# Semaphore waits across the attention and expert pipeline: waits at count zero removed, the output-buffer handshake re-based, and the first expert-down wait dropped

A Trainium2 kernel in raw Bass, reviewed for correctness before it was run.

## The reference

~~~python
import numpy as np
import jax
import jax.numpy as jnp
def _softmax(x, axis=-1):
    return jax.nn.softmax(x, axis=axis)
def _gelu(x):
    return jax.nn.gelu(x, approximate=True)
def _silu(x):
    return jax.nn.silu(x)
def _sigmoid(x):
    return jax.nn.sigmoid(x)
def _layernorm(x, axis=-1, eps=1e-05):
    m = jnp.mean(x, axis=axis, keepdims=True)
    v = jnp.var(x, axis=axis, keepdims=True)
    return (x - m) / jnp.sqrt(v + eps)
def _scatter_add(tgt, idx, src, axis=0):
    return tgt.at[idx].add(src)
def _segment_sum(src, seg, n):
    return jax.ops.segment_sum(src, seg, n)
kernel_name = 'mk_adaln_attn_ffn_d1_seqx_r8_04c0f9'
def setup_inputs(seed: int=0):
    np.random.seed(seed)
    _w = jnp.asarray
    def _rec_inputs():
        import jax
        import jax.numpy as jnp
        _rk = jax.random.key(seed)
        x = -0.0003929 + 0.9999 * jax.random.normal(jax.random.fold_in(_rk, 1), (8, 128, 128), jnp.float32)
        _lenS = 128 - jax.random.randint(jax.random.fold_in(_rk, 7), (8,), 0, max(1, 128 // 4) + 1, jnp.int32)
        _lenS2 = 128 - jax.random.randint(jax.random.fold_in(_rk, 8), (8,), 0, max(1, 128 // 4) + 1, jnp.int32)
        itok_B_0_63 = jax.random.randint(jax.random.fold_in(_rk, 11), (8,), 0, 64, jnp.int32)
        condB_zX = jax.random.uniform(jax.random.fold_in(_rk, 12), (8,), jnp.float32, 0.0, 0.983423)
        condB_zY = jax.random.uniform(jax.random.fold_in(_rk, 13), (8,), jnp.float32, 0.0, 0.979075)
        condB_zR = jax.random.uniform(jax.random.fold_in(_rk, 14), (8,), jnp.float32, 0.0, 0.9968)
        return (x, itok_B_0_63, condB_zX, condB_zY, condB_zR)
    x, itok_B_0_63, condB_zX, condB_zY, condB_zR = _rec_inputs()
    def _L0_cond_setup():
        import jax, jax.numpy as jnp
        import numpy as np
        NUM_CATEGORIES = 64
        INPUT_DIM = 128
        HIDDEN_DIM = 128
        B = 32
        S = 64
        key = jax.random.key(seed)
        kx, kc, kw = jax.random.split(key, 3)
        x = jax.random.normal(kx, (B, S, INPUT_DIM), dtype=jnp.float32)
        cat_ids = jax.random.randint(kc, (B,), 0, NUM_CATEGORIES, dtype=jnp.int32)
        W = 0.02 * jax.random.normal(kw, (NUM_CATEGORIES, INPUT_DIM, HIDDEN_DIM), dtype=jnp.float32)
        b = jnp.zeros((NUM_CATEGORIES, HIDDEN_DIM), dtype=jnp.float32)
        return {'x': x, 'cat_ids': cat_ids, 'W': W, 'b': b}
    _L0_cond_all = _L0_cond_setup()
    _L0_cond_in = {k: v for k, v in _L0_cond_all.items() if k in ('W', 'b')}
    del _L0_cond_all
    def _L0_attn_setup():
        import jax, jax.numpy as jnp
        import numpy as np
        import math
        D_MODEL = 128
        N_HEADS = 16
        D_HEAD = D_MODEL // N_HEADS
        LSR_RANK = 32
        B, T = (4, 256)
        key = jax.random.key(seed)
        ks = jax.random.split(key, 11)
        s = 1.0 / math.sqrt(D_MODEL)
        x = jax.random.normal(ks[0], (B, T, D_MODEL), dtype=jnp.float32)
        Wq = jax.random.uniform(ks[1], (D_MODEL, D_MODEL), minval=-s, maxval=s)
        bq = jax.random.uniform(ks[2], (D_MODEL,), minval=-s, maxval=s)
        Wk = jax.random.uniform(ks[3], (D_MODEL, D_MODEL), minval=-s, maxval=s)
        bk = jax.random.uniform(ks[4], (D_MODEL,), minval=-s, maxval=s)
        Wv = jax.random.uniform(ks[5], (D_MODEL, D_MODEL), minval=-s, maxval=s)
        bv = jax.random.uniform(ks[6], (D_MODEL,), minval=-s, maxval=s)
        Wo = jax.random.uniform(ks[7], (D_MODEL, D_MODEL), minval=-s, maxval=s)
        bo = jax.random.uniform(ks[8], (D_MODEL,), minval=-s, maxval=s)
        Wq_lsr = jax.random.normal(ks[9], (N_HEADS, D_HEAD, LSR_RANK)) / math.sqrt(D_HEAD)
        Wk_lsr = jax.random.normal(ks[10], (N_HEADS, D_HEAD, LSR_RANK)) / math.sqrt(D_HEAD)
        return {'x': x, 'Wq': Wq, 'bq': bq, 'Wk': Wk, 'bk': bk, 'Wv': Wv, 'bv': bv, 'Wo': Wo, 'bo': bo, 'Wq_lsr': Wq_lsr, 'Wk_lsr': Wk_lsr}
    _L0_attn_all = _L0_attn_setup()
    _L0_attn_in = {k: v for k, v in _L0_attn_all.items() if k in ('Wq', 'bq', 'Wk', 'bk', 'Wv', 'bv', 'Wo', 'bo', 'Wq_lsr', 'Wk_lsr')}
    del _L0_attn_all
    def _L0_cond2_setup():
        import jax, jax.numpy as jnp
        import numpy as np
        key = jax.random.key(seed)
        k1, k2, k3, k4 = jax.random.split(key, 4)
        B, H, W = (64, 128, 128)
        return {'y': jax.random.uniform(k1, (B, H, W), dtype=jnp.float32), 'zX': jax.random.uniform(k2, (B, 1), dtype=jnp.float32), 'zY': jax.random.uniform(k3, (B, 1), dtype=jnp.float32), 'zR': jax.random.uniform(k4, (B, 1), dtype=jnp.float32), 'dx': 1, 'dy': 1}
    _L0_cond2_all = _L0_cond2_setup()
    _L0_cond2_in = {k: v for k, v in _L0_cond2_all.items() if k in ()}
    del _L0_cond2_all
    def _L0_ffn_setup():
        import jax, jax.numpy as jnp
        import numpy as np
        E = 8
        TOP_K = 2
        D = 128
        H = 2 * D
        key = jax.random.key(seed)
        k0, k1, k2, k3, k4 = jax.random.split(key, 5)
        scale = 0.02
        x = jax.random.normal(k0, (4, 256, D), dtype=jnp.float32)
        Wg = jax.random.normal(k1, (D, E), dtype=jnp.float32) * scale
        W1 = jax.random.normal(k2, (E, D, H), dtype=jnp.float32) * scale
        W2 = jax.random.normal(k3, (E, D, H), dtype=jnp.float32) * scale
        W3 = jax.random.normal(k4, (E, H, D), dtype=jnp.float32) * scale
        return {'x': x, 'Wg': Wg, 'W1': W1, 'W2': W2, 'W3': W3}
    _L0_ffn_all = _L0_ffn_setup()
    _L0_ffn_in = {k: v for k, v in _L0_ffn_all.items() if k in ('Wg', 'W1', 'W2', 'W3')}
    del _L0_ffn_all
    return {'x': x, 'itok_B_0_63': itok_B_0_63, 'condB_zX': condB_zX, 'condB_zY': condB_zY, 'condB_zR': condB_zR, 'L0_cond_W': _L0_cond_in['W'], 'L0_cond_b': _L0_cond_in['b'], 'L0_attn_Wq': _L0_attn_in['Wq'], 'L0_attn_bq': _L0_attn_in['bq'], 'L0_attn_Wk': _L0_attn_in['Wk'], 'L0_attn_bk': _L0_attn_in['bk'], 'L0_attn_Wv': _L0_attn_in['Wv'], 'L0_attn_bv': _L0_attn_in['bv'], 'L0_attn_Wo': _L0_attn_in['Wo'], 'L0_attn_bo': _L0_attn_in['bo'], 'L0_attn_Wq_lsr': _L0_attn_in['Wq_lsr'], 'L0_attn_Wk_lsr': _L0_attn_in['Wk_lsr'], 'L0_ffn_Wg': _L0_ffn_in['Wg'], 'L0_ffn_W1': _L0_ffn_in['W1'], 'L0_ffn_W2': _L0_ffn_in['W2'], 'L0_ffn_W3': _L0_ffn_in['W3']}
def reference(x, itok_B_0_63, condB_zX, condB_zY, condB_zR, L0_cond_W, L0_cond_b, L0_attn_Wq, L0_attn_bq, L0_attn_Wk, L0_attn_bk, L0_attn_Wv, L0_attn_bv, L0_attn_Wo, L0_attn_bo, L0_attn_Wq_lsr, L0_attn_Wk_lsr, L0_ffn_Wg, L0_ffn_W1, L0_ffn_W2, L0_ffn_W3):
    import jax
    import jax.numpy as jnp
    def _L0_cond_ref(x, cat_ids, W, b):
        import jax, jax.numpy as jnp
        import numpy as np
        NUM_CATEGORIES = 64
        INPUT_DIM = 128
        HIDDEN_DIM = 128
        B = 32
        S = 64
        selected_W = W[cat_ids]
        selected_b = b[cat_ids]
        out = jnp.einsum('bsd,bdh->bsh', x, selected_W) + selected_b[:, None, :]
        return out
    def _L0_attn_ref(x, Wq, bq, Wk, bk, Wv, bv, Wo, bo, Wq_lsr, Wk_lsr):
        import jax, jax.numpy as jnp
        import numpy as np
        import math
        D_MODEL = 128
        N_HEADS = 16
        D_HEAD = D_MODEL // N_HEADS
        LSR_RANK = 32
        B, T = (4, 256)
        Bq, Tq, _ = x.shape
        def split_heads(y):
            return y.reshape(Bq, Tq, N_HEADS, D_HEAD).transpose(0, 2, 1, 3)
        q = split_heads(x @ Wq.T + bq)
        k = split_heads(x @ Wk.T + bk)
        v = split_heads(x @ Wv.T + bv)
        q_lr = jnp.einsum('bhtd,hdr->bhtr', q, Wq_lsr)
        k_lr = jnp.einsum('bhtd,hdr->bhtr', k, Wk_lsr)
        scale = 1.0 / math.sqrt(max(LSR_RANK, 1))
        scores = jnp.einsum('bhir,bhjr->bhij', q_lr, k_lr) * scale
        causal_mask = jnp.triu(jnp.ones((Tq, Tq), dtype=bool), k=1)
        scores = jnp.where(causal_mask, jnp.float32(-jnp.inf), scores)
        attn = jax.nn.softmax(scores, axis=-1)
        y = jnp.einsum('bhij,bhjd->bhid', attn, v)
        y = y.transpose(0, 2, 1, 3).reshape(Bq, Tq, D_MODEL)
        return y @ Wo.T + bo
    def _L0_cond2_ref(y, zX, zY, zR, dx, dy):
        import jax, jax.numpy as jnp
        import numpy as np
        yp_x = jnp.pad(y, ((0, 0), (0, 0), (1, 1)), mode='reflect')
        lap_x = (yp_x[:, :, :-2] - 2.0 * y + yp_x[:, :, 2:]) / (dx * dx)
        yp_y = jnp.pad(y, ((0, 0), (1, 1), (0, 0)), mode='reflect')
        lap_y = (yp_y[:, :-2, :] - 2.0 * y + yp_y[:, 2:, :]) / (dy * dy)
        du_dt = zX[:, :, None] * lap_x + zY[:, :, None] * lap_y + zR[:, :, None] * y * (1.0 - y)
        return du_dt
    def _L0_ffn_ref(x, Wg, W1, W2, W3):
        import jax, jax.numpy as jnp
        import numpy as np
        E = 8
        TOP_K = 2
        D = 128
        H = 2 * D
        logits = jnp.einsum('bsd,de->bse', x, Wg)
        top_vals, top_idx = jax.lax.top_k(logits, TOP_K)
        probs = jax.nn.softmax(top_vals, axis=-1)
        onehot = jax.nn.one_hot(top_idx, E, dtype=x.dtype)
        weights = jnp.einsum('bsk,bske->bse', probs, onehot)
        out = jnp.zeros_like(x)
        for e in range(E):
            u = jnp.einsum('bsd,dh->bsh', x, W1[e])
            v = jnp.einsum('bsd,dh->bsh', x, W2[e])
            h = u * jax.nn.sigmoid(u) * v
            y = jnp.einsum('bsh,hd->bsd', h, W3[e])
            out = out + y * weights[..., e][..., None]
        return out
    x = x + _L0_attn_ref(_L0_cond_ref(x, itok_B_0_63, L0_cond_W, L0_cond_b), L0_attn_Wq, L0_attn_bq, L0_attn_Wk, L0_attn_bk, L0_attn_Wv, L0_attn_bv, L0_attn_Wo, L0_attn_bo, L0_attn_Wq_lsr, L0_attn_Wk_lsr)
    x = x + _L0_ffn_ref(_L0_cond2_ref(x, condB_zX[:, None], condB_zY[:, None], condB_zR[:, None], 1, 1), L0_ffn_Wg, L0_ffn_W1, L0_ffn_W2, L0_ffn_W3)
    return x
_drawn_inputs = setup_inputs
def setup_inputs(seed=0):
    import zlib
    import numpy as np
    out = dict(_drawn_inputs(seed))
    spreads = {'L0_cond_b': (0.0, 0.1)}
    factors = {'condB_zX': 2.922,
     'condB_zY': 4.148,
     'L0_cond_W': 3.619,
     'L0_attn_Wq': 8.0,
     'L0_attn_bq': 8.0,
     'L0_attn_Wk': 8.0,
     'L0_attn_bk': 8.0,
     'L0_attn_Wq_lsr': 8.0,
     'L0_attn_Wk_lsr': 8.0}
    for name, (base, spread) in spreads.items():
        noise = np.random.default_rng([zlib.crc32(name.encode()), seed]).standard_normal(out[name].shape)
        drawn = base * np.exp(spread * noise) if base else spread * noise
        out[name] = jnp.asarray(drawn.astype(out[name].dtype))
    for name, factor in factors.items():
        out[name] = (out[name] * factor).astype(out[name].dtype)
    return out
~~~

## The kernel before

This version passed the check below.

Parts that the change does not touch are left out, as marked.

~~~python
import concourse.bass as bass
from concourse import mybir
from contextlib import ExitStack
def adaln_attention_reaction_moe(
    nc: bass.Bass,
    x: bass.AP,
    category: bass.AP,
    coef_x: bass.AP,
    coef_y: bass.AP,
    coef_r: bass.AP,
    cond_w: bass.AP,
    cond_b: bass.AP,
    wq: bass.AP,
    bq: bass.AP,
    wk: bass.AP,
    bk: bass.AP,
    wv: bass.AP,
    bv: bass.AP,
    wo: bass.AP,
    bo: bass.AP,
    wq_lsr: bass.AP,
    wk_lsr: bass.AP,
# ... lines 23 to 27 left out
):
# ... lines 29 to 33 left out
    ALU = mybir.AluOpType
    ACT = mybir.ActivationFunctionType
    AX = mybir.AxisListType.X
    B, T, D = x.shape
    CATS = cond_w.shape[0]
    H, DH, RANK = wq_lsr.shape
    E, _, HID = w1.shape
    PAIRS = B // 2
    HALF = B // 2
    QR = 4
    QC = H // QR
    SLOTS = 2 * E
    GROUPS = 2 * QR
    SCALE = float(RANK) ** -0.5
    MASKED = -1e30
    assert D == T == H * DH == 128 and HID == 256 and B == 8 and QC == 4
    ctx = ExitStack()
    with ctx:
        def sb(name, shape, dt=F32):
            return ctx.enter_context(nc.sbuf_tensor(name, shape, dt))
        def pb(name):
            return ctx.enter_context(nc.psum_tensor(name, [128, 512], F32))
        def sem(name):
            return ctx.enter_context(nc.semaphore(name))
# ... lines 58 to 89 left out
        w12_lo = sb("w12_lo", [D, 2, E, HID], F32R)
        coef = sb("coef", [T, PAIRS, 4, 2])
        xT = sb("xT", [D, B, T])
        hT = sb("hT", [D, B, T])
        qk_all = sb("qk_all", [128, PAIRS, 2, 2 * T])
        v_all = sb("v_all", [T, PAIRS, 2, D])
        xbo_all = sb("xbo_all", [T, PAIRS, 2, D])
        qk = sb("qk", [128, 2, 2, T])
        k_head = sb("k_head", [128, 2, QR, QC, T])
# ... lines 99 to 129 left out
        acc = sb("acc", [T, 2, D])
        result = sb("result", [T, 2, D])
        ps_uv = [pb("ps_uv0"), pb("ps_uv1")]
        ps_s = [pb("ps_s0"), pb("ps_s1")]
# ... lines 134 to 173 left out
        hT_mm = sem("hT_mm")
        hT_cp = sem("hT_cp")
        q_mm = sem("q_mm")
        q_cp = sem("q_cp")
        k_mm = sem("k_mm")
        k_cp = sem("k_cp")
        v_mm = sem("v_mm")
        v_cp = sem("v_cp")
        qk_staged = sem("qk_staged")
        v_staged = sem("v_staged")
        k_masked = sem("k_masked")
        s_done = sem("s_done")
        max_done = sem("max_done")
        exp_done = sem("exp_done")
        pT_done = sem("pT_done")
        pT_cp = sem("pT_cp")
        av_done = sem("av_done")
        yraw_cp = sem("yraw_cp")
        inv_done = sem("inv_done")
# ... lines 193 to 201 left out
        coef_staged = sem("coef_staged")
        react_done = sem("react_done")
        rx_done = sem("rx_done")
        dup_done = sem("dup_done")
# ... lines 206 to 210 left out
        lg_mm = sem("lg_mm")
        top_done = sem("top_done")
        index_done = sem("index_done")
        index_f = sem("index_f")
# ... lines 215 to 218 left out
        gap_tanh = sem("gap_tanh")
        uv_done = sem("uv_done")
        tanh_done = sem("tanh_done")
        silu_done = sem("silu_done")
        hid_done = sem("hid_done")
        y_done = sem("y_done")
        acc_done = sem("acc_done")
        out_done = sem("out_done")
        block = ctx.enter_context(nc.Block())
        @block.sync
        def _(sp):
            sp.dma_start(cat_row[:, :], category.rearrange("(a b) -> a b", a=1)).then_inc(in_cat, 16)
            sp.dma_start(x_nat[:, 0:HALF, :], x[0:HALF].rearrange("b t d -> t b d")).then_inc(in_x[0], 16)
            sp.wait_ge(in_cat, 16)
            for b in range(B):
                cat = sp.value_load(cat_row[0:1, b:b + 1], min_val=0, max_val=CATS - 1)
                sp.dma_start(cond_w_sb[:, b, :], cond_w[bass.ds(cat, 1), :, :].rearrange("a d h -> (a d) h"))\
                  .then_inc(in_cond_w[b], 16)
            sp.dma_start(x_nat[:, HALF:B, :], x[HALF:B].rearrange("b t d -> t b d")).then_inc(in_x[1], 16)
            for i, w in enumerate((w1, w2)):
                sp.dma_start(w12_nat[:, i, :, :], w.rearrange("e d h -> d e h")).then_inc(in_w12[i], 16)
            sp.dma_start(w3_sb[:, :, :, :], w3.rearrange("e (c h) d -> h e c d", c=2)).then_inc(in_w3, 16)
            with sp.Fori(0, PAIRS) as f:
                sp.wait_ge(acc_done, E * f + E)
                sp.dma_start(out[bass.ds(2 * f, 2)].rearrange("b t d -> t b d"), result[:, :, :])\
                  .then_inc(out_done, 16)
            sp.wait_ge(out_done, 16 * PAIRS)
        @block.gpsimd
        def _(pool):
            pool.memset(ident[:, :], 0.0).then_inc(c_id, 1)
            pool.memset(causal_b[:, :, :], 0.0).then_inc(c_causal, 1)
            pool.memset(head_rows[:, :], 1.0).then_inc(c_heads, 1)
            pool.memset(stencil[:, :], 0.0).then_inc(c_stencil, 1)
            pool.iota(part_i[:, :], pattern=[[0, 1]], base=0, channel_multiplier=1).then_inc(c_iota, 1)
            pool.iota(expert_i[:, :], pattern=[[1, E]], base=0, channel_multiplier=0).then_inc(c_iota, 1)
            pool.wait_ge(c_id, 1)
            pool.affine_select(out=ident[:, :], in_=ident[:, :], compare_op=ALU.not_equal, fill=1.0,
                               base=0, pattern=[[-1, 128]], channel_multiplier=1).then_inc(c_id, 1)
            pool.wait_ge(c_heads, 1)
            pool.affine_select(out=head_rows[:, :], in_=head_rows[:, :], compare_op=ALU.is_ge, fill=0.0,
                               base=0, pattern=[[-DH, H]], channel_multiplier=1).then_inc(c_heads, 1)
            pool.wait_ge(c_heads, 2)
            pool.affine_select(out=head_rows[:, :], in_=head_rows[:, :], compare_op=ALU.is_ge, fill=0.0,
                               base=DH - 1, pattern=[[DH, H]], channel_multiplier=-1).then_inc(c_heads, 1)
            pool.wait_ge(c_causal, 1)
            pool.affine_select(out=causal_b[:, :, :], in_=causal_b[:, :, :], compare_op=ALU.is_ge, fill=MASKED,
                               base=0, pattern=[[0, QC], [-1, T]], channel_multiplier=1).then_inc(c_causal, 1)
            for n, (first, size, base, value) in enumerate(
                    [(0, T, 0, -2.0), (0, T, 1, 1.0), (0, T, -1, 1.0), (0, 1, -1, 2.0), (T - 1, 1, 2 - T, 2.0)]):
# ... lines 268 to 296 left out
            mask_keys(range(QR))
            with pool.Fori(0, PAIRS - 1) as f:
                sides(f + 1)
                mask_keys(range(QR))
        @block.scalar
        def _(act):
# ... lines 303 to 317 left out
            def exps(p, g):
                G = GROUPS * p + g
                act.wait_ge(max_done, G + 1)
                if g >= 2 or not isinstance(p, int):
                    act.wait_ge(pT_done, G - 1)
                for c in range(QC):
# ... lines 324 to 327 left out
            def copy_probsT(p, g):
                G = GROUPS * p + g
                act.wait_ge(pT_done, G + 1)
                if g >= 2 or not isinstance(p, int):
                    act.wait_ge(av_done, G - 1)
                nc.scalar.activation(probsT[:, g % 2, :, :], ps_t[:, :].rearrange("j (c i) -> j c i", c=QC), ACT.Copy)\
                    .then_inc(pT_cp, 1)
            def copy_yT(p):
                act.wait_ge(yT_mm, p + 1)
                nc.scalar.activation(yT[:, :, :], ps_m[:, 0:2 * T].rearrange("h (b i) -> h b i", b=2), ACT.Identity,
                                     bias=cols_in[:, 2:3]).then_inc(yT_cp, 1)
            def reaction(p):
                act.wait_ge(x1_done, p + 1)
                act.wait_ge(coef_staged, p + 1)
                for b in range(2):
                    last = nc.scalar.activation(react[:, b, :], x1[:, b, 1:D + 1], ACT.Identity,
                                                scale=coef_p[:, 2, b:b + 1], bias=coef_p[:, 3, b:b + 1])
                last.then_inc(react_done, 1)
            def copy_duT(p):
                act.wait_ge(duT_mm, p + 1)
                nc.scalar.activation(duT[:, :, :], ps_m[:, 0:2 * T].rearrange("d (b s) -> d b s", b=2), ACT.Copy)\
                    .then_inc(duT_cp, 1)
            def tanh_slot(f, s):
                act.wait_ge(uv_done, SLOTS * f + s + 1)
                nc.scalar.activation(tanh_u[:, s % 2, :], ps_uv[s % 2][:, 0:2 * T], ACT.Tanh, scale=0.5)\
                    .then_inc(tanh_done, 1)
# ... lines 354 to 360 left out
            def copy_q(half):
                act.wait_ge(q_mm, half + 1)
                nc.scalar.activation(qk_all[:, 2 * half:2 * half + 2, 0, :],
                                     ps_y[0][:, :].rearrange("h (p t) -> h p t", p=2), ACT.Identity,
                                     bias=cols_in[:, 0:1]).then_inc(q_cp, 1)
            def copy_v(half):
                act.wait_ge(v_mm, half + 1)
# ... lines 368 to 383 left out
            fill = {0: [lambda: copy_xT(1)], 2: [lambda: copy_q(1)], 3: [lambda: copy_v(1), lambda: round_w12(0)],
                    4: [lambda: round_w12(1)], 5: [lambda: round_w12(2)], 6: [lambda: round_w12(3)]}
            for g in range(GROUPS + 1):
                if g < GROUPS:
                    exps(0, g)
                if g >= 1:
# ... lines 390 to 394 left out
            copy_duT(0)
            with act.Fori(0, PAIRS - 1) as f:
                for s in range(SLOTS):
                    tanh_slot(f, s)
                    if s < GROUPS:
                        exps(f + 1, s)
                    if 1 <= s <= GROUPS:
                        copy_probsT(f + 1, s - 1)
                    if s == 0:
                        tanh_gap(f)
                    if s == 11:
                        copy_yT(f + 1)
                    if s == 12:
                        reaction(f + 1)
                    if s == 14:
                        copy_duT(f + 1)
            for s in range(SLOTS):
                tanh_slot(PAIRS - 1, s)
                if s == 0:
                    tanh_gap(PAIRS - 1)
        @block.vector
        def _(dve):
            def row_max(p, g):
                dve.wait_ge(s_done, GROUPS * p + g + 1)
                nc.vector.tensor_reduce(neg_max[:, g % 2, :], ps_s[g % 2][:, :].rearrange("i (c j) -> i c j", c=QC),
                                        AX, ALU.max, negate=True).then_inc(max_done, 1)
            def stage_pair(p, gone):
                dve.wait_ge(s_done, GROUPS * gone)
                nc.vector.tensor_copy(qk[:, :, :, :], qk_all[:, bass.ds(p, 1), :, :]
                                      .rearrange("h p i (b t) -> h (p i) b t", b=2)).then_inc(qk_staged, 1)
                dve.wait_ge(av_done, GROUPS * gone)
                nc.vector.tensor_copy(
                    v_pad[:, :, :].rearrange("j n (r x) -> j n r x", r=QR)[:, :, :, 0:DH],
                    v_all[:, bass.ds(p, 1), :, :].rearrange("j p b (c r d) -> j (p b c) r d", c=QC, r=QR))\
                    .then_inc(v_staged, 1)
            def copy_yraw(p, b):
                dve.wait_ge(av_done, GROUPS * p + QR * (b + 1))
                nc.vector.tensor_copy(yT_raw[:, b, :], ps_m[:, T * b:T * b + T]).then_inc(yraw_cp, 1)
            def invert_sums(p):
                dve.wait_ge(exp_done, GROUPS * (p + 1))
                nc.vector.reciprocal(inv_sum[:, :], row_sum[:, :, :, :].rearrange("i b c r -> i (b c r)"))\
                    .then_inc(inv_done, 1)
            def norm_y(p):
                dve.wait_ge(ytr_done, p + 1)
                dve.wait_ge(inv_done, p + 1)
                nc.vector.tensor_tensor(
                    y_nat[:, :, :].rearrange("i b (h d) -> i (b h) d", h=H),
                    ps_m[:, 0:2 * D].rearrange("i (n d) -> i n d", d=DH),
                    inv_sum[:, :].rearrange("i (n a) -> i n a", a=1).to_broadcast([T, 2 * H, DH]),
                    ALU.mult).then_inc(ynorm_done, 1)
            def first_residual(p):
                dve.wait_ge(o_done, p + 1)
                nc.vector.tensor_tensor(x1[:, :, 1:D + 1], ps_m[:, 0:2 * D].rearrange("t (b d) -> t b d", b=2),
                                        xbo_all[:, bass.ds(p, 1), :, :].rearrange("t p b d -> t (p b) d"),
                                        ALU.add).then_inc(x1_done, 1)
                dve.wait_ge(react_done, p)
                nc.vector.tensor_copy(coef_p[:, :, :], coef[:, bass.ds(p, 1), :, :]
                                      .rearrange("t p k b -> t (p k) b")).then_inc(coef_staged, 1)
                dve.wait_ge(x1_done, p + 1)
                nc.vector.tensor_copy(x1[:, :, 0:D + 2:D + 1], x1[:, :, 2:D:D - 3]).then_inc(x1_edges, 1)
            def diffuse(p):
                dve.wait_ge(react_done, p + 1)
                nc.vector.tensor_tensor(react_x[:, :, :], react[:, :, :], x1[:, :, 1:D + 1], ALU.mult)\
                    .then_inc(rx_done, 1)
                dve.wait_ge(side_done, p + 1)
                dve.wait_ge(rx_done, p + 1)
                for b in range(2):
                    nc.vector.scalar_tensor_tensor(du_part[:, b, :], side_sum[:, b, :], coef_p[:, 0, b:b + 1],
                                                   react_x[:, b, :], ALU.mult, ALU.add).then_inc(dup_done, 1)
                dve.wait_ge(lap_done, p + 1)
                for b in range(2):
                    dve.wait_ge(dup_done, 2 * p + b + 1)
                    last = nc.vector.scalar_tensor_tensor(du[:, b, :], ps_m[:, D * b:D * b + D],
                                                          coef_p[:, 1, b:b + 1], du_part[:, b, :],
                                                          ALU.mult, ALU.add)
                last.then_inc(du_done, 1)
            def split_duT(p):
                dve.wait_ge(uv_done, SLOTS * p)
                dve.wait_ge(duT_cp, p + 1)
                flat = duT[:, :, :].rearrange("d b t -> d (b t)")
                nc.vector.tensor_copy(duT_hi[:, :], flat).then_inc(duh_cp, 1)
                dve.wait_ge(duh_cp, p + 1)
                nc.vector.tensor_tensor(duT_lo[:, :], flat, duT_hi[:, :].bitcast(F32), ALU.subtract)\
                    .then_inc(dul_cp, 1)
            def rank_experts(f):
                dve.wait_ge(lg_mm, f + 1)
                nc.vector.tensor_copy(logits[:, :, :], ps_m[:, 0:2 * E].rearrange("t (b e) -> t b e", b=2))
                for b in range(2):
                    last = nc.vector.max(top8[:, b, :], ps_m[:, E * b:E * b + E])
                last.then_inc(top_done, 1)
                dve.wait_ge(top_done, f + 1)
                nc.vector.tensor_tensor(gap[:, :].rearrange("t (b a) -> t b a", a=1), top8[:, :, 0:1],
                                        top8[:, :, 1:2], ALU.subtract).then_inc(gap_done, 1)
                for b in range(2):
                    last = nc.vector.max_index(top_i[:, b, :], top8[:, b, :], logits[:, b, :])
                last.then_inc(index_done, 1)
                dve.wait_ge(index_done, f + 1)
                nc.vector.tensor_copy(top_f[:, :, :], top_i[:, :, 0:2]).then_inc(index_f, 1)
            def weigh_experts(f):
                dve.wait_ge(gap_tanh, f + 1)
# ... lines 495 to 499 left out
                for b in range(2):
                    for k in range(2):
                        nc.vector.tensor_scalar(pick[:, k, b, :], expert_f[:, :], top_f[:, b, k:k + 1],
                                                gate2[:, b, k:k + 1], ALU.is_equal, ALU.mult).then_inc(picked, 1)
                dve.wait_ge(picked, 4 * f + 4)
                nc.vector.tensor_tensor(gates[:, :, :], pick[:, 0, :, :], pick[:, 1, :, :], ALU.add)\
                    .then_inc(gates_done, 1)
            def silu(f, s):
                dve.wait_ge(tanh_done, SLOTS * f + s + 1)
                nc.vector.scalar_tensor_tensor(silu_u[:, s % 2, :], tanh_u[:, s % 2, :], 1.0,
                                               ps_uv[s % 2][:, 0:2 * T], ALU.add, ALU.mult).then_inc(silu_done, 1)
            def gate_hidden(f, s):
                dve.wait_ge(silu_done, SLOTS * f + s + 1)
                nc.vector.tensor_tensor(hidden[:, s % 2, :, :].rearrange("h b t -> h (b t)"), silu_u[:, s % 2, :],
                                        ps_uv[s % 2][:, 2 * T:4 * T], ALU.mult).then_inc(hid_done, 1)
            def add_expert(f, e):
                dve.wait_ge(y_done, SLOTS * f + 2 * e + 2)
                if e == 0:
                    dve.wait_ge(gates_done, f + 1)
                else:
                    dve.wait_ge(acc_done, E * f + e)
                if e == E - 1:
                    dve.wait_ge(out_done, 16 * f)
                for b in range(2):
                    base = x1[:, b, 1:D + 1] if e == 0 else acc[:, b, :]
                    into = result[:, b, :] if e == E - 1 else acc[:, b, :]
                    last = nc.vector.scalar_tensor_tensor(into, ps_y[e % 2][:, D * b:D * b + D],
                                                          gates[:, b, e:e + 1], base, ALU.mult, ALU.add)
                last.then_inc(acc_done, 1)
            def bias_h(half):
                dve.wait_ge(hT_mm, half + 1)
                part = slice(HALF * half, HALF * half + HALF)
                nc.vector.tensor_tensor(hT[:, part, :], ps_uv[1][:, :].rearrange("d (b t) -> d b t", b=HALF),
                                        cond_bias[:, part].rearrange("d (b a) -> d b a", a=1)
                                        .to_broadcast([D, HALF, T]), ALU.add).then_inc(hT_cp, 1)
            def bias_k(half):
                dve.wait_ge(k_mm, half + 1)
                nc.vector.tensor_scalar(qk_all[:, 2 * half:2 * half + 2, 1, :],
                                        ps_y[1][:, :].rearrange("h (p t) -> h p t", p=2), bk_fold[:, 0:1], None,
                                        ALU.add).then_inc(k_cp, 1)
            def w1_rest(q):
                dve.wait_ge(hi_done, q + 1)
                nc.vector.tensor_tensor(w12_lo[:, 0, 2 * q:2 * q + 2, :], w12_nat[:, 0, 2 * q:2 * q + 2, :],
                                        w12_hi[:, 0, 2 * q:2 * q + 2, :].bitcast(F32), ALU.subtract)\
                    .then_inc(lo_done, 1)
            nc.vector.memset(v_pad[:, :, :], 0.0).then_inc(c_zero, 1)
            dve.wait_ge(c_id, 2)
            nc.vector.tensor_copy(ident_b[:, :], ident[:, :]).then_inc(c_id, 1)
            dve.wait_ge(in_cond_b, 32)
            dve.wait_ge(c_iota, 2)
            nc.vector.tensor_copy(cat_f[:, :], cat_i[:, :]).then_inc(cast_done, 1)
            nc.vector.tensor_copy(part_f[:, :], part_i[:, :]).then_inc(cast_done, 1)
            nc.vector.tensor_copy(expert_f[:, :], expert_i[:, :]).then_inc(cast_done, 1)
            dve.wait_ge(cast_done, 3)
            nc.vector.tensor_scalar(onehot[:, :], cat_f[:, :], part_f[:, 0:1], None, ALU.is_equal)\
                .then_inc(onehot_done, 1)
            dve.wait_ge(proj_tr, 1)
            nc.vector.tensor_copy(proj_wT[:, :, :], ps_s[0][:, 0:384].rearrange("d (i h) -> d i h", i=3))\
                .then_inc(proj_cp, 1)
            dve.wait_ge(fold_mm, 1)
            dve.wait_ge(c_heads, 3)
            nc.vector.scalar_tensor_tensor(
                fold[:, :].rearrange("k (h d) -> k h d", h=H), ps_t[:, 0:128].rearrange("k (h d) -> k h d", h=H), SCALE,
                head_rows[:, :].rearrange("k (h a) -> k h a", a=1).to_broadcast([128, H, DH]), ALU.mult, ALU.mult)\
                .then_inc(fold_cp, 1)
            dve.wait_ge(cb_mm, 1)
            nc.vector.tensor_copy(cond_bias[:, :], ps_y[0][:, 0:B]).then_inc(cb_cp, 1)
            dve.wait_ge(cb_cp, 1)
            bias_h(0)
            dve.wait_ge(wk_mm, 1)
            nc.vector.tensor_copy(wkT[:, :], ps_y[1][:, 0:128]).then_inc(wk_cp, 1)
            nc.vector.tensor_copy(bk_fold[:, :], ps_y[1][:, 128:129]).then_inc(wk_cp, 1)
            dve.wait_ge(wk_cp, 2)
            bias_k(0)
            dve.wait_ge(k_cp, 1)
            dve.wait_ge(q_cp, 1)
            dve.wait_ge(v_cp, 1)
            dve.wait_ge(c_zero, 1)
            stage_pair(0, 0)
            dve.wait_ge(in_coef, 48)
            def rows(i):
                return coef_rows[:, i, :].rearrange("t (p b) -> t p b", b=2)
            nc.vector.tensor_copy(coef[:, :, 0, :], rows(0)).then_inc(coef_done, 1)
            nc.vector.tensor_copy(coef[:, :, 1, :], rows(1)).then_inc(coef_done, 1)
            nc.vector.tensor_scalar(coef[:, :, 2, :], rows(2), -1.0, None, ALU.mult).then_inc(coef_done, 1)
            nc.vector.scalar_tensor_tensor(coef[:, :, 3, :], rows(0), -2.0, rows(2), ALU.mult, ALU.add)\
                .then_inc(coef_done, 1)
            fill = {1: [lambda: bias_h(1)], 3: [lambda: bias_k(1), lambda: copy_yraw(0, 0)],
                    4: [lambda: w1_rest(0)], 5: [lambda: w1_rest(1), lambda: copy_yraw(0, 0)],
                    6: [lambda: w1_rest(2)], 7: [lambda: w1_rest(3)]}
            fill[3] = fill[3][:1]
            for g in range(GROUPS):
                row_max(0, g)
                for step in fill.get(g, []):
                    step()
            copy_yraw(0, 1)
            invert_sums(0)
            norm_y(0)
            dve.wait_ge(k_cp, 2)
            dve.wait_ge(q_cp, 2)
            dve.wait_ge(v_cp, 2)
            stage_pair(1, 1)
            dve.wait_ge(xbo_done, 2)
            dve.wait_ge(coef_done, 4)
            first_residual(0)
            diffuse(0)
            split_duT(0)
            with dve.Fori(0, PAIRS - 1) as f:
                for s in range(SLOTS):
                    silu(f, s)
                    if s < GROUPS:
                        row_max(f + 1, s)
                    gate_hidden(f, s)
                    if s == 0:
                        rank_experts(f)
                    if s == 1:
                        weigh_experts(f)
                    if s >= 2 and s % 2 == 0:
                        add_expert(f, s // 2 - 1)
                    if s == 5:
# ... lines 620 to 623 left out
                    if s == 10:
                        norm_y(f + 1)
                        stage_pair((f + 2) % PAIRS, f + 2)
                    if s == 12:
                        first_residual(f + 1)
# ... lines 629 to 632 left out
                add_expert(f, E - 1)
            for s in range(SLOTS):
                silu(PAIRS - 1, s)
                gate_hidden(PAIRS - 1, s)
                if s == 0:
                    rank_experts(PAIRS - 1)
                if s == 1:
                    weigh_experts(PAIRS - 1)
                if s >= 2 and s % 2 == 0:
                    add_expert(PAIRS - 1, s // 2 - 1)
            add_expert(PAIRS - 1, E - 1)
        @block.tensor
        def _(pe):
            mm = nc.tensor.matmul
            def transpose_x(half):
                pe.wait_ge(in_x[half], 16)
                if half:
                    pe.wait_ge(v_cp, half)
                for b in range(HALF):
                    last = nc.tensor.transpose(ps_uv[0][:, T * b:T * b + T], x_nat[:, HALF * half + b, :], ident[:, :])
                last.then_inc(xT_mm, 1)
            def condition(half):
                pe.wait_ge(xT_cp, half + 1)
                pe.wait_ge(hT_cp, half)
                for b in range(HALF):
                    pe.wait_ge(in_cond_w[HALF * half + b], 16)
                    last = mm(ps_uv[1][:, T * b:T * b + T], cond_w_sb[:, HALF * half + b, :],
                              xT[:, HALF * half + b, :], start=True, stop=True)
                last.then_inc(hT_mm, 1)
            def project_q(half):
                pe.wait_ge(hT_cp, half + 1)
                pe.wait_ge(q_cp, half)
                mm(ps_y[0][:, :], proj_wT[:, 0, :], hT[:, HALF * half:HALF * half + HALF, :],
                   start=True, stop=True).then_inc(q_mm, 1)
            def project_k(half):
                pe.wait_ge(k_cp, half)
                mm(ps_y[1][:, :], wkT[:, :], hT[:, HALF * half:HALF * half + HALF, :],
                   start=True, stop=True).then_inc(k_mm, 1)
            def project_v(half):
                pe.wait_ge(xT_cp, half + 1)
                for b in range(HALF):
                    last = mm(ps_uv[0][:, D * b:D * b + D], hT[:, HALF * half + b, :], proj_wT[:, 1, :],
                              start=True, stop=True)
                last.then_inc(v_mm, 1)
            def scores(p, g):
                G = GROUPS * p + g
                b, r = g // QR, g % QR
                pe.wait_ge(k_masked, QR * p + r + 1)
                if g >= 2 or not isinstance(p, int):
                    pe.wait_ge(exp_done, G - 1)
                mm(ps_s[g % 2][:, :], ident_b[:, :], causal_b[:, :, :], start=True, stop=False)
                mm(ps_s[g % 2][:, :], qk[:, 0, b, :], k_head[:, b, r, :, :], start=False, stop=True)\
                    .then_inc(s_done, 1)
            def transpose_probs(p, g):
                G = GROUPS * p + g
                pe.wait_ge(exp_done, G + 1)
                pe.wait_ge(pT_cp, G)
                for c in range(QC):
                    last = nc.tensor.transpose(ps_t[:, T * c:T * c + T], probs[:, g % 2, c, :], ident[:, :])
                last.then_inc(pT_done, 1)
            def weigh_values(p, g):
                b, r = g // QR, g % QR
                pe.wait_ge(pT_cp, GROUPS * p + g + 1)
                if g == 0:
                    pe.wait_ge(v_staged, p + 1)
                    pe.wait_ge(top_done, p)
                if g == QR:
                    pe.wait_ge(yraw_cp, 2 * p + 1)
                for c in range(QC):
                    last = mm(ps_m[32 * c:32 * c + 32, T * b:T * b + T], v_pad[:, QC * b + c, 32 * r:32 * r + 32],
                              probsT[:, g % 2, c, :], start=r == 0, stop=r == QR - 1)
                last.then_inc(av_done, 1)
            def transpose_y(p):
                pe.wait_ge(yraw_cp, 2 * p + 2)
                for b in range(2):
                    last = nc.tensor.transpose(ps_m[:, D * b:D * b + D], yT_raw[:, b, :], ident[:, :])
                last.then_inc(ytr_done, 1)
            def transpose_y_back(p):
                pe.wait_ge(ynorm_done, p + 1)
                for b in range(2):
                    last = nc.tensor.transpose(ps_m[:, T * b:T * b + T], y_nat[:, b, :], ident[:, :])
                last.then_inc(yT_mm, 1)
            def project_out(p):
                pe.wait_ge(yT_cp, p + 1)
                for b in range(2):
                    last = mm(ps_m[:, D * b:D * b + D], yT[:, b, :], proj_wT[:, 2, :], start=True, stop=True)
                last.then_inc(o_done, 1)
            def laplace_tokens(p):
# ... lines 721 to 727 left out
            def score_experts(p):
                pe.wait_ge(duT_cp, p + 1)
                for b in range(2):
                    last = mm(ps_m[:, E * b:E * b + E], duT[:, b, :], w_gate_sb[:, :], start=True, stop=True)
                last.then_inc(lg_mm, 1)
            def expert_up(f, s):
                e, c = s // 2, s % 2
                if s == 0:
                    pe.wait_ge(dul_cp, f + 1)
                if s >= 2:
                    pe.wait_ge(hid_done, SLOTS * f + s - 1)
                for i in range(2):
                    w_hi = w12_hi[:, i, e, 128 * c:128 * c + 128]
                    w_lo = w12_lo[:, i, e, 128 * c:128 * c + 128]
                    into = ps_uv[s % 2][:, 2 * T * i:2 * T * i + 2 * T]
                    mm(into, w_hi, duT_hi[:, :], start=True, stop=False)
                    mm(into, w_hi, duT_lo[:, :], start=False, stop=False)
                    last = mm(into, w_lo, duT_hi[:, :], start=False, stop=True)
                last.then_inc(uv_done, 1)
            def expert_down(f, s):
                e, c = s // 2, s % 2
                pe.wait_ge(hid_done, SLOTS * f + s + 1)
                if s == 0:
                    pe.wait_ge(acc_done, E * f)
                elif c == 0 and e >= 2:
                    pe.wait_ge(acc_done, E * f + e - 1)
                for b in range(2):
                    last = mm(ps_y[e % 2][:, D * b:D * b + D], hidden[:, s % 2, b, :], w3_sb[:, e, c, :],
                              start=c == 0 and b == 0, stop=c == 1, skip_group_check=True)
                last.then_inc(y_done, 1)
            pe.wait_ge(c_id, 2)
            pe.wait_ge(in_proj, 48)
            for i in range(3):
                last = nc.tensor.transpose(ps_s[0][:, 128 * i:128 * i + 128], proj_w[:, i, :], ident[:, :])
            last.then_inc(proj_tr, 1)
            pe.wait_ge(in_lsr, 32)
            for i in range(2):
                last = nc.tensor.transpose(ps_s[1][0:RANK, 128 * i:128 * i + 128], lsr_nat[:, i, :], ident[:, :])
            last.then_inc(lsr_tr, 1)
            transpose_x(0)
            pe.wait_ge(lsr_cp, 1)
            mm(ps_t[:, 0:128], lsrT[:, 1, :], lsrT[:, 0, :], start=True, stop=True).then_inc(fold_mm, 1)
            pe.wait_ge(onehot_done, 1)
            mm(ps_y[0][:, 0:B], cond_b_sb[:, :], onehot[:, :], start=True, stop=True).then_inc(cb_mm, 1)
            condition(0)
            pe.wait_ge(fold_cp, 1)
            pe.wait_ge(in_wk, 16)
# ... lines 775 to 785 left out
            fill = {0: transpose_x, 1: condition, 2: project_q, 3: lambda half: (project_k(half), project_v(half))}
            for g in range(GROUPS + 2):
                if g < GROUPS:
                    scores(0, g)
                if 1 <= g <= GROUPS:
                    transpose_probs(0, g - 1)
                if g >= 2:
# ... lines 793 to 804 left out
            pe.wait_ge(in_w3, 16)
            with pe.Fori(0, PAIRS - 1) as f:
                for s in range(SLOTS):
                    expert_up(f, s)
                    if s < GROUPS:
                        scores(f + 1, s)
                    if s == SLOTS - 1:
                        score_experts(f + 1)
                    if s >= 1:
                        expert_down(f, s - 1)
                    if 1 <= s <= GROUPS:
                        transpose_probs(f + 1, s - 1)
                    if 2 <= s <= GROUPS + 1:
                        weigh_values(f + 1, s - 2)
                    if s == 10:
# ... lines 820 to 826 left out
                    if s == 14:
                        transpose_du(f + 1)
                expert_down(f, SLOTS - 1)
            for s in range(SLOTS):
                expert_up(PAIRS - 1, s)
                if s >= 1:
                    expert_down(PAIRS - 1, s - 1)
            expert_down(PAIRS - 1, SLOTS - 1)
_INS = ["x", "itok_B_0_63", "condB_zX", "condB_zY", "condB_zR", "L0_cond_W", "L0_cond_b", "L0_attn_Wq", "L0_attn_bq",
        "L0_attn_Wk", "L0_attn_bk", "L0_attn_Wv", "L0_attn_bv", "L0_attn_Wo", "L0_attn_bo", "L0_attn_Wq_lsr",
        "L0_attn_Wk_lsr", "L0_ffn_Wg", "L0_ffn_W1", "L0_ffn_W2", "L0_ffn_W3"]
_OUT = ((8, 128, 128), "float32")
def kernel(**inputs):
# ... lines 840 to 845 left out
    for name in _INS:
        a = _np.ascontiguousarray(inputs[name])
        arrays[f"in_{name}_dram"] = a
        args.append(nc.dram_tensor(f"in_{name}_dram", a.shape, _mybir.dt.from_np(a.dtype), kind="ExternalInput").ap())
    shape, dtype = _OUT
    args.append(nc.dram_tensor("out_dram", shape, _mybir.dt.from_np(_np.dtype(dtype)), kind="ExternalOutput").ap())
# ... lines 852 to 855 left out
~~~

## The change

The change removes every semaphore wait whose target is zero and therefore orders nothing. First-use cases skip their wait in Python, through `if half:`, `gone is not None` or `isinstance(p, int)`. The output buffer gets a first-use token instead: a memset of `result` adds one to `out_done`, and both waits on that semaphore move up by one. `expert_down` loses its slot-0 wait on `acc_done`, because the `hid_done` wait just before it already follows the previous pair's accumulation in VectorE order.

~~~diff
--- before.py
+++ after.py
@@ -241,9 +241,9 @@
             with sp.Fori(0, PAIRS) as f:
                 sp.wait_ge(acc_done, E * f + E)
                 sp.dma_start(out[bass.ds(2 * f, 2)].rearrange("b t d -> t b d"), result[:, :, :])\
                   .then_inc(out_done, 16)
-            sp.wait_ge(out_done, 16 * PAIRS)
+            sp.wait_ge(out_done, 16 * PAIRS + 1)
         @block.gpsimd
         def _(pool):
             pool.memset(ident[:, :], 0.0).then_inc(c_id, 1)
             pool.memset(causal_b[:, :, :], 0.0).then_inc(c_causal, 1)
@@ -418,12 +418,14 @@
                 dve.wait_ge(s_done, GROUPS * p + g + 1)
                 nc.vector.tensor_reduce(neg_max[:, g % 2, :], ps_s[g % 2][:, :].rearrange("i (c j) -> i c j", c=QC),
                                         AX, ALU.max, negate=True).then_inc(max_done, 1)
             def stage_pair(p, gone):
-                dve.wait_ge(s_done, GROUPS * gone)
+                if gone is not None:
+                    dve.wait_ge(s_done, GROUPS * gone)
                 nc.vector.tensor_copy(qk[:, :, :, :], qk_all[:, bass.ds(p, 1), :, :]
                                       .rearrange("h p i (b t) -> h (p i) b t", b=2)).then_inc(qk_staged, 1)
-                dve.wait_ge(av_done, GROUPS * gone)
+                if gone is not None:
+                    dve.wait_ge(av_done, GROUPS * gone)
                 nc.vector.tensor_copy(
                     v_pad[:, :, :].rearrange("j n (r x) -> j n r x", r=QR)[:, :, :, 0:DH],
                     v_all[:, bass.ds(p, 1), :, :].rearrange("j p b (c r d) -> j (p b c) r d", c=QC, r=QR))\
                     .then_inc(v_staged, 1)
@@ -446,9 +448,10 @@
                 dve.wait_ge(o_done, p + 1)
                 nc.vector.tensor_tensor(x1[:, :, 1:D + 1], ps_m[:, 0:2 * D].rearrange("t (b d) -> t b d", b=2),
                                         xbo_all[:, bass.ds(p, 1), :, :].rearrange("t p b d -> t (p b) d"),
                                         ALU.add).then_inc(x1_done, 1)
-                dve.wait_ge(react_done, p)
+                if not isinstance(p, int):
+                    dve.wait_ge(react_done, p)
                 nc.vector.tensor_copy(coef_p[:, :, :], coef[:, bass.ds(p, 1), :, :]
                                       .rearrange("t p k b -> t (p k) b")).then_inc(coef_staged, 1)
                 dve.wait_ge(x1_done, p + 1)
                 nc.vector.tensor_copy(x1[:, :, 0:D + 2:D + 1], x1[:, :, 2:D:D - 3]).then_inc(x1_edges, 1)
@@ -468,9 +471,10 @@
                                                           coef_p[:, 1, b:b + 1], du_part[:, b, :],
                                                           ALU.mult, ALU.add)
                 last.then_inc(du_done, 1)
             def split_duT(p):
-                dve.wait_ge(uv_done, SLOTS * p)
+                if not isinstance(p, int):
+                    dve.wait_ge(uv_done, SLOTS * p)
                 dve.wait_ge(duT_cp, p + 1)
                 flat = duT[:, :, :].rearrange("d b t -> d (b t)")
                 nc.vector.tensor_copy(duT_hi[:, :], flat).then_inc(duh_cp, 1)
                 dve.wait_ge(duh_cp, p + 1)
@@ -518,9 +522,9 @@
                     dve.wait_ge(gates_done, f + 1)
                 else:
                     dve.wait_ge(acc_done, E * f + e)
                 if e == E - 1:
-                    dve.wait_ge(out_done, 16 * f)
+                    dve.wait_ge(out_done, 16 * f + 1)
                 for b in range(2):
                     base = x1[:, b, 1:D + 1] if e == 0 else acc[:, b, :]
                     into = result[:, b, :] if e == E - 1 else acc[:, b, :]
                     last = nc.vector.scalar_tensor_tensor(into, ps_y[e % 2][:, D * b:D * b + D],
@@ -542,8 +546,9 @@
                 nc.vector.tensor_tensor(w12_lo[:, 0, 2 * q:2 * q + 2, :], w12_nat[:, 0, 2 * q:2 * q + 2, :],
                                         w12_hi[:, 0, 2 * q:2 * q + 2, :].bitcast(F32), ALU.subtract)\
                     .then_inc(lo_done, 1)
             nc.vector.memset(v_pad[:, :, :], 0.0).then_inc(c_zero, 1)
+            nc.vector.memset(result[:, :, :], 0.0).then_inc(out_done, 1)
             dve.wait_ge(c_id, 2)
             nc.vector.tensor_copy(ident_b[:, :], ident[:, :]).then_inc(c_id, 1)
             dve.wait_ge(in_cond_b, 32)
             dve.wait_ge(c_iota, 2)
@@ -574,9 +579,9 @@
             dve.wait_ge(k_cp, 1)
             dve.wait_ge(q_cp, 1)
             dve.wait_ge(v_cp, 1)
             dve.wait_ge(c_zero, 1)
-            stage_pair(0, 0)
+            stage_pair(0, None)
             dve.wait_ge(in_coef, 48)
             def rows(i):
                 return coef_rows[:, i, :].rearrange("t (p b) -> t p b", b=2)
             nc.vector.tensor_copy(coef[:, :, 0, :], rows(0)).then_inc(coef_done, 1)
@@ -652,21 +657,24 @@
                     last = nc.tensor.transpose(ps_uv[0][:, T * b:T * b + T], x_nat[:, HALF * half + b, :], ident[:, :])
                 last.then_inc(xT_mm, 1)
             def condition(half):
                 pe.wait_ge(xT_cp, half + 1)
-                pe.wait_ge(hT_cp, half)
+                if half:
+                    pe.wait_ge(hT_cp, half)
                 for b in range(HALF):
                     pe.wait_ge(in_cond_w[HALF * half + b], 16)
                     last = mm(ps_uv[1][:, T * b:T * b + T], cond_w_sb[:, HALF * half + b, :],
                               xT[:, HALF * half + b, :], start=True, stop=True)
                 last.then_inc(hT_mm, 1)
             def project_q(half):
                 pe.wait_ge(hT_cp, half + 1)
-                pe.wait_ge(q_cp, half)
+                if half:
+                    pe.wait_ge(q_cp, half)
                 mm(ps_y[0][:, :], proj_wT[:, 0, :], hT[:, HALF * half:HALF * half + HALF, :],
                    start=True, stop=True).then_inc(q_mm, 1)
             def project_k(half):
-                pe.wait_ge(k_cp, half)
+                if half:
+                    pe.wait_ge(k_cp, half)
                 mm(ps_y[1][:, :], wkT[:, :], hT[:, HALF * half:HALF * half + HALF, :],
                    start=True, stop=True).then_inc(k_mm, 1)
             def project_v(half):
                 pe.wait_ge(xT_cp, half + 1)
@@ -685,18 +693,20 @@
                     .then_inc(s_done, 1)
             def transpose_probs(p, g):
                 G = GROUPS * p + g
                 pe.wait_ge(exp_done, G + 1)
-                pe.wait_ge(pT_cp, G)
+                if g >= 1 or not isinstance(p, int):
+                    pe.wait_ge(pT_cp, G)
                 for c in range(QC):
                     last = nc.tensor.transpose(ps_t[:, T * c:T * c + T], probs[:, g % 2, c, :], ident[:, :])
                 last.then_inc(pT_done, 1)
             def weigh_values(p, g):
                 b, r = g // QR, g % QR
                 pe.wait_ge(pT_cp, GROUPS * p + g + 1)
                 if g == 0:
                     pe.wait_ge(v_staged, p + 1)
-                    pe.wait_ge(top_done, p)
+                    if not isinstance(p, int):
+                        pe.wait_ge(top_done, p)
                 if g == QR:
                     pe.wait_ge(yraw_cp, 2 * p + 1)
                 for c in range(QC):
                     last = mm(ps_m[32 * c:32 * c + 32, T * b:T * b + T], v_pad[:, QC * b + c, 32 * r:32 * r + 32],
@@ -746,11 +756,9 @@
                 last.then_inc(uv_done, 1)
             def expert_down(f, s):
                 e, c = s // 2, s % 2
                 pe.wait_ge(hid_done, SLOTS * f + s + 1)
-                if s == 0:
-                    pe.wait_ge(acc_done, E * f)
-                elif c == 0 and e >= 2:
+                if c == 0 and e >= 2:
                     pe.wait_ge(acc_done, E * f + e - 1)
                 for b in range(2):
                     last = mm(ps_y[e % 2][:, D * b:D * b + D], hidden[:, s % 2, b, :], w3_sb[:, e, c, :],
                               start=c == 0 and b == 0, stop=c == 1, skip_group_check=True)
~~~

## The check

The check is the build for the chip, then a run in the instruction-level simulator with its race detector on. The run must end, and the outputs must be finite and agree with the reference within bounds. The ways it can end:

A. it passes
B. a data race: two accesses to the same memory (SBUF, PSUM or DRAM) that nothing orders, a PSUM bank conflict among them
C. a semaphore race: a wait that different increments can meet, or an increment or clear that is not ordered with a wait and can change what the wait sees
D. deadlock or hang: instructions wait on each other for ever, whether the build finds the cycle, the simulator stops, or the run times out
E. NaN or inf turns up in an output or on the way
F. wrong values: finite, but they differ from the reference by more than the check allows
G. a read of memory that was never written or still holds another tile's data, or an access out of bounds
H. the build refuses the kernel: no space, an operand or instruction that the hardware rules do not allow, or a check of the builder such as low-precision accumulation
I. the chip stops the program with an error

## The review, before the run

**1. `out_done`, now raised by two kinds of producer.** This place deserves the least trust. The new `nc.vector.memset(result[:, :, :], 0.0).then_inc(out_done, 1)` adds 1, and each SP store adds 16. VectorE waits for `16 * f + 1` and SP ends on `16 * PAIRS + 1`.
- The targets are 1, 17, 33 and 49 for f = 0 to 3, then 65. The supply is 1 + 4·16 = 65, so no wait starves.
- Could a different set of increments meet a wait? Store f is issued after `acc_done >= E * f + E`. The last of those increments comes from `add_expert(f, E-1)`, which itself sits behind `out_done >= 16*f + 1`. When that wait runs, only the memset and stores 0 to f−1 can have counted, for a maximum of exactly 16f+1.
- Two stores are never in flight together, so partial engine completions of a later store cannot fill the count of an earlier one.
- The Trainium skill's DMA page advises a dedicated semaphore that is 0 at first DMA use, with waits at multiples of 16. This code departs from that. The hazard behind the advice, overlapping completions, is absent here. The remaining risk is a tool that enforces the convention literally.

**2. `result` buffer.** The memset precedes the first write of `result` on the same engine, and `out_done >= 1` orders the two. The store reads after `acc_done`. The rewrite in pair f waits for all 16 increments of store f−1. Safe.

**3. The removed `pe.wait_ge(acc_done, E * f)`.** This is the only removed wait that was ever non-zero.
- `expert_down(f, 0)` overwrites `ps_y[0]`, last read by `add_expert(f-1, 6)`. PE still waits for `hid_done >= SLOTS*f + 1`, raised by `gate_hidden(f, 0)`. VectorE issues that after `add_expert(f-1, 7)`, which waited for expert 6 through `acc_done`.
- `expert_down(f, 2)` overwrites `ps_y[1]`, last read by `add_expert(f-1, 7)`. Its `hid_done >= SLOTS*f + 3` comes from a still later VectorE instruction.
- The argument needs a later VectorE completion to cover earlier VectorE reads. The passing version already relies on this: in `rank_experts` the logits copy reads `ps_m` with no increment, and PE reuses that bank after `top_done` from the last `max`.
- Experts 2 to 7 keep `acc_done >= E*f + e - 1`. The tail pair follows the same order. No bank conflict found.

**4. Waits dropped in Python.** Each was zero in the dropped case.
- `stage_pair(0, None)` replaces gone = 0. Calls with 1 and `f + 2` still wait.
- `first_residual` and `split_duT` drop the wait for integer p. The visible integer calls use p = 0, and loop calls pass a register expression.
- `transpose_probs` keeps `pT_cp` for g ≥ 1 and for every loop call. At p = 0, g = 0 the target was 0.
- `weigh_values(0, 0)` waited for `top_done >= 0`. Loop calls still wait for `f + 1`.
- `condition`, `project_q` and `project_k` drop only half = 0. Half 1 still waits for 1.

**5. Deadlock.** The only new dependency is on the memset, which sits near the head of VectorE's stream and waits for nothing. Every other edit removes a wait or leaves its target unchanged.

**6. Build.** `16 * f + 1` has the same form as the existing `E * f + E`. The memset writes an fp32 SBUF tile. A semaphore raised by two engines has a precedent in `c_id`, though none is visible that mixes compute and DMA.

**7. Numerics, layouts, uninitialised reads.** No arithmetic, shape or access pattern changes. `result` is fully overwritten before each store, so the zeros never reach DRAM.

Chances: A 0.81, B 0.04, C 0.06, D 0.02, E 0.01, F 0.01, G 0.01, H 0.03, I 0.01.

Forecast: A

## The result

The version passed the check.

## Which parts matter

Each of these was run through the same check:

- the change without its part at lines 450 to 472 (from `dve.wait_ge(react_done, p)`) of the kernel before: passed the check
- the change without its part at lines 689 to 752 (from `pe.wait_ge(pT_cp, G)`) of the kernel before: passed the check

## Why

**The re-based `out_done`.** Two producers now raise this semaphore. The memset `nc.vector.memset(result[:, :, :], 0.0).then_inc(out_done, 1)` gives 1, and each of the four stores gives 16. The waits in `add_expert` ask for 1, 17, 33 and 49, and SP ends on 65, which is exactly 1 + 4·16.

No other set of increments can meet a wait. Store f is issued behind `sp.wait_ge(acc_done, E * f + E)`. The last of those increments comes from `add_expert(f, E-1)`, itself behind `dve.wait_ge(out_done, 16 * f + 1)`. So when that wait runs, only the memset and stores 0 to f−1 can count, and their full sum is 16f + 1. The wait is met only at that sum, with every earlier store complete.

Two small slips would have broken this; neither was run.
- **The memset added but the waits left at `16 * f` and `16 * PAIRS`.** For f ≥ 1 the wait could be met by 1 + 16(f−1) + 15, with one share of store f−1 still outstanding. VectorE would then rewrite `result` under the store. SP could likewise end at 64 with part of the last store in flight.
- **The waits raised but no memset.** VectorE stands at `out_done >= 1` in `add_expert(0, 7)`. The only remaining producer is SP's first store, which comes after SP's `acc_done >= 8`. The eighth increment comes from that same `add_expert(0, 7)`, after its wait, so neither engine would move.

**The dropped `pe.wait_ge(acc_done, E * f)`.** It used to tell PE that the previous pair's reads of both `ps_y` banks were over. The remaining wait says so too.
- `ps_y[0]` was last read by `add_expert(f-1, 6)`. VectorE then runs `add_expert(f-1, 7)`, which waits for `acc_done >= E*(f-1) + 7`, and only later `gate_hidden(f, 0)`. PE's `hid_done >= SLOTS*f + 1` needs that last one.
- `ps_y[1]` was last read by `add_expert(f-1, 7)`. `expert_down(f, 2)` waits for `hid_done >= SLOTS*f + 3`, raised by `gate_hidden(f, 2)`, later in the same VectorE stream. In the code shown, no wait that leads to `expert_down(f, 2)` names that read; the order rests on a later VectorE completion covering an earlier read.

The version without the part at lines 689 to 752, which keeps the old `acc_done` wait, passed as well. Both forms pass, so for this check the wait was redundant. Deferring `add_expert(f, E - 1)` past `gate_hidden` of slot 2 of the next pair would remove the order on `ps_y[1]` (not run).

**The guards in Python.** Each skips a wait only where its target was 0: `stage_pair(0, None)`, half 0 of `condition`, `project_q` and `project_k`, pair 0 in `first_residual`, `split_duT` and `weigh_values`, and pair 0, group 0 in `transpose_probs`. The loop calls shown pass an expression in `f`, so `not isinstance(p, int)` keeps their waits. The version with the old waits at lines 450 to 472 also passed.

**Not settled.** The `out_done` edits, the guards in `stage_pair` and those in the three projection steps were not left out in any run. The memset scheme is present in the new version and in both partial ones, so it is acceptable to the check, but nothing shows that it was needed. The kernel before, with waits at zero, also passed.

## On a chip

The simulator accepted a DMA semaphore that stands at 1 before its first store and is waited on at 16f + 1, while the Trainium skill's DMA page asks for a dedicated semaphore, 0 at first DMA use, with waits at multiples of 16. Whether a chip run tolerates that is not shown, and the stream-order argument for `ps_y[1]` was not tried on a chip either. The count argument itself rests on the code.

## The review in hindsight

The forecast was right. The deciding step was the `out_done` count: "The targets are 1, 17, 33 and 49 for f = 0 to 3, then 65", together with "Two stores are never in flight together". That closes both ways the wait could fail: starving, and being met by a partial sum.

The second step that mattered was following `hid_done` back to the last readers of each `ps_y` bank, and stating openly that the bank argument needs a later VectorE completion to cover an earlier read. The run that keeps the old wait passed too, which agrees with calling it redundant.

One sentence could be clearer. "Every other edit removes a wait or leaves its target unchanged" holds if the two `out_done` targets that rose by one are taken as part of the new dependency on the memset. Section 1 had already counted them, so the conclusion does not suffer.

## What to carry to other kernels

Prefer a semaphore that counts DMAs alone and is 0 at the first of them. Where one does gain a small extra increment, recompute every wait on it and ask whether the extra count plus a partial completion of the last transfer can reach the target. When a wait is dropped as implied by another, trace the remaining semaphore to its producer, a compute instruction, and confirm that every reader of the reused bank comes earlier in that producer's stream or is covered by a wait earlier in that stream. A guard that skips a first-use wait removes no ordering where the target was zero; check that the target was zero and that loop calls with a register index still take the wait.
